# A change to a kernel

A Trainium2 kernel in raw Bass. Each change is traced through the code before it is run; then its result is given, and at the end why.

## The inputs

From the reference program:

~~~python
kernel_name = 'mk_adaln_d1_jaxref_r8_e50d73'
_drawn_inputs = setup_inputs
def setup_inputs(seed: int=0):
    np.random.seed(seed)
    _w = jnp.asarray
    def _L0_attn_setup():
        import jax, jax.numpy as jnp
        import numpy as np
        H, D, R, S, K, EV = (8, 32, 6, 2, 2, 2)
        HID = 256
        DV = D * EV
        KEY_DIM = H * D
        VAL_DIM = KEY_DIM * EV
        key = jax.random.key(seed)
        ks = jax.random.split(key, 9)
        b, t = (2, 128)
        def lin(k, fan_in, shape):
            return jax.random.normal(k, shape, jnp.float32) * fan_in ** (-0.5)
        return {'hidden_states': jax.random.normal(ks[0], (b, t, HID), jnp.float32), 'Wq': lin(ks[1], HID, (HID, KEY_DIM)), 'Wk': lin(ks[2], HID, (HID, KEY_DIM)), 'Wv': lin(ks[3], HID, (HID, VAL_DIM)), 'Wq_exp': lin(ks[4], D, (H, D, D * R)), 'Wk_exp': lin(ks[5], D, (H, D, D * R)), 'Wgate': lin(ks[6], D, (D, R - S)), 'Wg': lin(ks[7], HID, (HID, VAL_DIM)), 'Wo': lin(ks[8], VAL_DIM, (VAL_DIM, HID))}
    _L0_attn_in = _L0_attn_setup()
    def _L0_ffn_setup():
        import jax, jax.numpy as jnp
        import numpy as np
        def ternary_quantize(t, threshold, scale):
            return jnp.where(t > threshold, scale, jnp.where(t < -threshold, -scale, 0.0)).astype(t.dtype)
        key = jax.random.key(seed)
        k1, k2, k3 = jax.random.split(key, 3)
        B, S, D = (4, 512, 256)
        x = jax.random.normal(k1, (B, S, D), dtype=jnp.float32)
        weight = jax.random.normal(k2, (D, D), dtype=jnp.float32) * 0.02
        rram_variation = jax.random.normal(k3, (D, D), dtype=jnp.float32) * 0.05
        return {'x': x, 'weight': weight, 'rram_variation': rram_variation}
    _L0_ffn_in = _L0_ffn_setup()
    _L0_c = _w((lambda *s: np.random.randn(*s).astype(np.float32) * 0.05)(8, 256))
    _L0_wmod = _w((lambda *s: np.random.randn(*s).astype(np.float32) * 0.05)(256, 6 * 256) * 256 ** (-0.5))
    _d = {'L0_attn_hidden_states': _L0_attn_in['hidden_states'], 'L0_attn_Wq': _L0_attn_in['Wq'], 'L0_attn_Wk': _L0_attn_in['Wk'], 'L0_attn_Wv': _L0_attn_in['Wv'], 'L0_attn_Wq_exp': _L0_attn_in['Wq_exp'], 'L0_attn_Wk_exp': _L0_attn_in['Wk_exp'], 'L0_attn_Wgate': _L0_attn_in['Wgate'], 'L0_attn_Wg': _L0_attn_in['Wg'], 'L0_attn_Wo': _L0_attn_in['Wo'], 'L0_ffn_weight': _L0_ffn_in['weight'], 'L0_ffn_rram_variation': _L0_ffn_in['rram_variation'], 'L0_c': _L0_c, 'L0_wmod': _L0_wmod}
    _x0 = _d['L0_attn_hidden_states']
    _d['L0_attn_hidden_states'] = jax.random.normal(jax.random.fold_in(jax.random.key(seed), 1), (8, 512, 256), dtype=_x0.dtype)
    del _x0
    return _d
def setup_inputs(seed=0):
    import zlib
    import numpy as np
    out = dict(_drawn_inputs(seed))
    spreads = {}
    factors = {'L0_attn_Wq': 7.058,
     'L0_attn_Wk': 7.278,
     'L0_attn_Wv': 5.675,
     'L0_attn_Wq_exp': 7.311,
     'L0_attn_Wk_exp': 7.384,
     'L0_attn_Wgate': 8.0,
     'L0_attn_Wg': 5.993,
     'L0_attn_Wo': 5.659,
     'L0_ffn_rram_variation': 8.0}
    for name, (base, spread) in spreads.items():
        noise = np.random.default_rng([zlib.crc32(name.encode()), seed]).standard_normal(out[name].shape)
        drawn = base * np.exp(spread * noise) if base else spread * noise
        out[name] = jnp.asarray(drawn.astype(out[name].dtype))
    for name, factor in factors.items():
        out[name] = (out[name] * factor).astype(out[name].dtype)
    return out
~~~

## The kernel

This version passes the check below. Parts that the changes do not touch are left out, as marked.

~~~python
from contextlib import ExitStack
import numpy as np
import concourse.bass as bass
from concourse import mybir
F32 = mybir.dt.float32
F32R = mybir.dt.float32r
BF16 = mybir.dt.bfloat16
ALU = mybir.AluOpType
ACT = mybir.ActivationFunctionType
X = mybir.AxisListType.X
NB, T, HID = 8, 512, 256
H, D, R, S = 8, 32, 6, 2
NE = R - S
DV = 2 * D
P = 128
QT = T // P
KC = HID // P
VC = H * DV // P
HG = P // D
SLOTS = S + 2
SCALE = float(D) ** -0.5
BIG = 1.0e30
EPS = 1e-5
FLT_MIN = 1.17549435e-38
TH_X, SC_X, TH_W, SC_W = 0.33, 0.5, 0.2, 0.6
STEPS = 2 * QT
MIX_FROM = 3
TILES = H * STEPS
RING = 3
V1 = (H - 2) * DV
KINDS = {
# ... lines 32 to 34 left out
def kind_at(i):
    return {-1: "pre", 0: "first", NB - 1: "last", NB: "tail"}.get(i, "mid")
def mixing(w):
    return (0, w) if w >= 0 else (-1, H + w)
def beside(kind, w, j):
    scores, before, after = KINDS[kind]
# ... lines 41 to 69 left out
AUX = {k: [x for w in range(H) for j in range(STEPS) for x in beside(k, w, j)] for k in KINDS}
ON_DVE = ("g", "lg", "un", "PV", "ao", "ff")
def every(x):
    return True
def by_dve(x):
    return x[0] in ON_DVE
def by_act(x):
    return x[0] not in ON_DVE
def started(i, which):
    n = {k: sum(map(which, a)) for k, a in AUX.items()}
    if isinstance(i, int):
        return sum(n[kind_at(k)] for k in range(-1, i))
    return i * n["mid"] + (n["pre"] + n["first"] - n["mid"])
def nth(i, kind, item, which):
    if item in AUX[kind]:
        a = AUX[kind]
        return started(i, which) + sum(map(which, a[:a.index(item) + 1]))
    old = item[:-1] + (item[-1] + 1,)
    kinds = {kind_at(i - 1)} if isinstance(i, int) else {"first", "mid"}
    left = {sum(map(which, AUX[k][AUX[k].index(old) + 1:])) for k in kinds}
    assert len(left) == 1, (item, kinds)
    return started(i, which) + (-left.pop())
def bank_of(kind, item):
    return (len(AUX[kind]) - AUX[kind].index(item)) % 2
def bank_before(kind, item):
    n = AUX[kind].index(item)
    if n >= 2:
        return AUX[kind][n - 2]
    if kind == "pre":
        return None
    old = AUX["pre" if kind == "first" else "last" if kind == "tail" else "mid"]
    x = old[-1] if bank_of(kind, item) == 1 else old[-2]
    return x[:-1] + (x[-1] - 1,)
def build(nc, x, wq, wk, wv, wq_exp, wk_exp, wgate, wg, wo, ffn_w_t, ffn_r_t, c_t, wmod, ident_in, gates, out):
    ctx = ExitStack()
    with ctx:
        def sb(name, shape, dt=F32):
            return ctx.enter_context(nc.sbuf_tensor(name, shape, dt))
        def sem(name):
            return ctx.enter_context(nc.semaphore(name))
        Wq = sb("Wq", [P, KC, HID])
        Wk = sb("Wk", [P, KC, HID])
        Wv = sb("Wv", [P, KC, H * DV])
        Wg = sb("Wg", [P, KC, H * DV])
        Wo = sb("Wo", [P, VC, HID])
# ... lines 115 to 119 left out
        ident = sb("ident", [P, P])
        identb = sb("identb", [P, P], BF16)
        ones = sb("ones", [P, 1])
        ffnW = sb("ffnW", [P, KC, HID])
        cT = sb("cT", [P, KC, NB])
        siluc = sb("siluc", [P, KC, NB])
        modT = sb("modT", [P, 4 * KC, NB])
        order = sb("order", [P, 1, NE])
# ... lines 128 to 130 left out
        xn = sb("xn", [P, QT, HID])
# ... lines 132 to 142 left out
        G = QT * H
        def small(name, n=NE):
            return sb(name, [P, G, n])
# ... lines 146 to 149 left out
        RW, NM, Z = small("RW", SLOTS), small("NM", SLOTS), small("Z", SLOTS)
        RWn, NMn, Zn = small("RWn", SLOTS), small("NMn", SLOTS), small("Zn", SLOTS)
# ... lines 152 to 157 left out
        QR = sb("QR", [P, 2, 2, T])
        KR = sb("KR", [P, 2, T])
        M = sb("M", [P, 2, 3, T], BF16)
# ... lines 161 to 165 left out
        probs = sb("probs", [P, 2, QT, SLOTS, T])
        AT = sb("AT", [P, 2, QT, T])
        scores = [ctx.enter_context(nc.psum_tensor(f"scores{i}", [P, 2, T], F32)) for i in range(RING)]
        aux = [ctx.enter_context(nc.psum_tensor(f"aux{i}", [P, T], F32)) for i in range(2)]
        wmodF = probs[:, 0, 0:2, :, :].rearrange("p a b c -> p (a b c)")[:, 0:KC * 6 * HID].rearrange(
            "p (k m) -> p k m", k=KC)
        ffnL = probs[:, 1, 0, :, :].rearrange("p b c -> p (b c)")[:, 0:2 * KC * HID].rearrange(
            "p (a k m) -> p a k m", a=2, k=KC)
        ffnA = probs[:, 1, 0, :, :].rearrange("p b c -> p (b c)")[:, 2 * KC * HID:4 * KC * HID].rearrange(
            "p (a k m) -> p a k m", a=2, k=KC)
        ec = gT[:, 0, 0:KC * NB].rearrange("p (k b) -> p k b", k=KC)
        gates_row = probs[0:NB, 0, 1, 2, :].rearrange("b (g c) -> b g c", g=2)
        gates_tmp = probs[0:NB, 0, 1, 3, :].rearrange("b (g c) -> b g c", g=2)
# ... lines 179 to 185 left out
        blocks_loaded = sem("blocks_loaded")
# ... lines 187 to 189 left out
        gates_full = sem("gates_full")
        gates_ready = sem("gates_ready")
        gates_stored = sem("gates_stored")
        gate_loaded = sem("gate_loaded")
        masks_loaded = [sem("masks_loaded_even"), sem("masks_loaded_odd")]
        qk_low = sem("qk_low")
        q_masked = sem("q_masked")
        qk_packed = [sem("qk_packed_even"), sem("qk_packed_odd")]
        weights_loaded = sem("weights_loaded")
        c_exp = sem("c_exp")
        silu_ready = sem("silu_ready")
        consts_ready = sem("consts_ready")
        pro_full = sem("pro_full")
        x_for_norm = sem("x_for_norm")
# ... lines 204 to 219 left out
        bias_ready = sem("bias_ready")
# ... lines 221 to 227 left out
        dve_chain = sem("dve_chain")
        pool_chain = sem("pool_chain")
        pool_passed = sem("pool_passed")
        W_DMAS = 10
        WAIT_W = 16 * W_DMAS
        PACK = 16 * 8
        LOWS = [("q", 0), ("q", 1), ("k", 0), ("k", 1)]
        QKPACK = 16 * 4
        MASKS = 16 * 3
        block = ctx.enter_context(nc.Block())
        def aux_is_full(eng, i, kind, item):
            eng.wait_ge(aux_full, nth(i, kind, item, every))
        def taken(eng, i, kind, item):
            if by_dve(item):
                eng.wait_ge(dve_took, nth(i, kind, item, by_dve))
            else:
                eng.wait_ge(act_took, nth(i, kind, item, by_act))
        def bank(kind, item):
            return aux[bank_of(kind, item)]
        def iterations(eng, body):
            body(-1, "pre")
            body(0, "first")
            with eng.Fori(1, NB - 1) as i:
                body(i, "mid")
            body(NB - 1, "last")
            body(NB, "tail")
        @block.sync
        def _(sp):
            for src, dst in ((wq, Wq), (wk, Wk), (wv, Wv), (wg, Wg), (wo, Wo)):
                sp.dma_start(dst[:], src.rearrange("(k p) m -> p k m", p=P)).then_inc(weights_loaded, 16)
            sp.dma_start(wmodF, wmod.rearrange("(k p) m -> p k m", p=P)).then_inc(weights_loaded, 16)
            for n, src in enumerate((wq_exp, wk_exp)):
                sp.dma_start(raw[:, n], src.rearrange("h d c -> d h c")).then_inc(raw_loaded, 16)
            sp.dma_start(ffnL[:, 0], ffn_w_t.rearrange("(k p) m -> p k m", p=P)).then_inc(weights_loaded, 16)
            sp.dma_start(ffnL[:, 1], ffn_r_t.rearrange("(k p) m -> p k m", p=P)).then_inc(weights_loaded, 16)
            sp.dma_start(cT[:], c_t.rearrange("(k p) m -> p k m", p=P)).then_inc(weights_loaded, 16)
            sp.dma_start(ident[:], ident_in).then_inc(weights_loaded, 16)
            sp.wait_ge(zeroed, 3)
            for g in range(HG):
                sp.dma_start(WgateB[D * g:D * (g + 1), g, :], wgate).then_inc(blocks_loaded, 16)
            sp.wait_ge(low_split, 4)
            for n, (dst_r, dst_s) in enumerate(((WqR, WqS), (WkR, WkS))):
                for src, dst in ((splitR[:, n], dst_r[:]), (splitS[:, n, :, 0::2], dst_s[:, :, 0, :]),
                                 (splitS[:, n, :, 1::2], dst_s[:, :, 2, :])):
                    for part in range(2):
                        for r in range(2):
                            sp.dma_start(dst[2 * D * part + r:2 * D * (part + 1):2].bitcast(F32),
                                         src[:, part].bitcast(F32)).then_inc(blocks_loaded, 16)
            sp.wait_ge(gates_ready, 1)
            sp.dma_start(gates, gates_row.rearrange("b g c -> b (g c)")).then_inc(gates_stored, 16)
            sp.wait_ge(gates_stored, 16)
            def rows_of(a, i):
                return a[bass.ds(i, 1), :, :].rearrange("a (t p) c -> p (a t) c", p=P)
            def load_gate(b, which):
                sp.dma_start(gate[:], gates[bass.ds(b, 1), which * HID:(which + 1) * HID].broadcast_to((P, HID))
                             ).then_inc(gate_loaded, 16)
            def pack_qk(h):
                rows = slice(D * (h % HG), D * (h % HG + 1))
                for n, src in enumerate((qT, kT)):
                    for r in range(2):
                        sp.dma_start(qkpack[2 * D * r:2 * D * (r + 1), h % 2, n, :].bitcast(F32),
                                     src[rows, h // HG, :, :].bitcast(F32)).then_inc(qk_packed[h % 2], 16)
            def body(i, kind):
                scores_, before, after = KINDS[kind]
                if kind == "pre":
                    sp.dma_start(xn[:], rows_of(x, 0)).then_inc(x_for_norm, 16)
                for w in range(H):
                    h = (w + 1) % H
                    rel = (w + 1) // H
                    if (rel == 0 and scores_) or (rel == 1 and after):
                        a = h % 2
                        if a == 0:
                            sp.wait_ge(low_ready, (i + rel) * H + (h + 2))
                        elif w > 0 or kind != "first":
                            sp.wait_ge(scores_full, i * TILES + STEPS * w)
                        for qk, parts in ((0, (0, 0, 1, 1)), (1, (0, 1, 0, 1))):
                            for r, part in enumerate(parts):
                                sp.dma_start(
                                    pack[D * r:D * (r + 1), a, qk, :, :].bitcast(F32),
                                    stage[S * D * a:S * D * (a + 1), qk, part, :].bitcast(F32),
                                ).then_inc(packed[a], 16)
                    if w % 2 == 0:
                        rel, h = (w + 2) // H, (w + 2) % H
                        if (rel == 0 and scores_) or (rel == 1 and after):
                            if rel == 1:
                                sp.wait_ge(qk_low, (i + 1) * (2 * KC) + (1 + LOWS.index(("k", 0))))
                            else:
                                aux_is_full(sp, i, kind, ("qR", w, 0))
                            pack_qk(h)
                            if scores_:
                                aux_is_full(sp, i, kind, ("qR", w + 1, 0))
                            pack_qk(h + 1)
                    if w == 2 and before:
                        taken(sp, i, kind, ("ao", 1, -1))
                        load_gate(i - 1, 1)
                    if w == 4 and kind != "pre" and after:
                        aux_is_full(sp, i, kind, ("ff", 1, -1) if before else ("hT", KC - 1, 0))
                        sp.dma_start(xn[:], rows_of(x, i + 1)).then_inc(x_for_norm, 16)
                    if w == 5 and before:
                        sp.wait_ge(out_ready, i)
                        sp.dma_start(rows_of(out, i - 1), xh[:]).then_inc(out_stored, 16)
                    if w == 5 and scores_:
                        sp.dma_start(xs[:], rows_of(x, i)).then_inc(x_for_sum, 16)
                        load_gate(i, 0)
            iterations(sp, body)
            sp.wait_ge(out_stored, 16 * NB)
        @block.gpsimd
        def _(pool):
            for dst in (WgateB[:], WqS[:, :, 1, :].bitcast(F32), WkS[:, :, 1, :].bitcast(F32)):
                nc.gpsimd.memset(dst, 0.0).then_inc(zeroed, 1)
            nc.gpsimd.memset(halfneg[:], -0.5).then_inc(pool_chain, 1)
            pool.wait_ge(pool_chain, 1)
            def root(b, k):
                pool.wait_ge(eps_ready[k], b + 1)
                nc.gpsimd.tensor_tensor(rstd[:], veps[:], halfneg[:], ALU.pow).then_inc(rstd_ready[k], 1)
            def body(i, kind):
                scores_, before, after = KINDS[kind]
                def low_part(item, dst, high, sem_):
                    if item[0] != "q":
                        taken(pool, i, kind, item)
                    nc.gpsimd.tensor_tensor(dst, dst.bitcast(F32), high.bitcast(F32), ALU.subtract).then_inc(sem_, 1)
                def low_of_qk(name, n):
                    dst = qT if name == "q" else kT
                    low_part((name, n, 1), dst[:, n, 1, :], dst[:, n, 0, :], qk_low)
                def mix_shared(rel, h, t):
                    b = i + rel
                    for s in range(S):
                        e = probs[:, h % 2, t, s, :]
                        last = nc.gpsimd.tensor_scalar(e, e, coef[:, h % 2, t, s:s + 1], 1.0, ALU.mult, ALU.mult)
                    last.then_inc(scaled, 1)
                    pool.wait_ge(scaled, b * (H * QT) + (h * QT + t + 1))
                    nc.gpsimd.tensor_tensor(probs[:, h % 2, t, 0, :], probs[:, h % 2, t, 0, :],
                                            probs[:, h % 2, t, 1, :], ALU.add).then_inc(half_mixed, 1)
                def mask_queries(rel, h):
                    a = h % 2
                    taken(pool, i, kind, ("qR", h, rel))
                    pool.wait_ge(masks_loaded[a], (i + rel) * (MASKS * H // 2) + MASKS * (h // 2 + 1))
                    nc.gpsimd.tensor_tensor(QR[:, a, 1, :], QR[:, a, 0, :], M[:, a, 1, :], ALU.mult).then_inc(q_masked, 1)
                    pool.wait_ge(q_masked, (i + rel) * (2 * H) + (2 * h + 1))
                    nc.gpsimd.tensor_tensor(QR[:, a, 0, :], QR[:, a, 0, :], M[:, a, 0, :], ALU.mult).then_inc(q_masked, 1)
                for w in range(H):
                    nxt, rel = (w + 1) % H, (w + 1) // H
                    prepares = (rel == 0 and scores_) or (rel == 1 and after)
                    if w == 6 and after:
                        aux_is_full(pool, i, kind, ("lg", 1))
                        low_of_qk("q", 0)
                        low_of_qk("q", 1)
                        low_of_qk("k", 0)
                    if prepares and nxt % 2 == 0:
                        for n, name in enumerate(("QS", "KS")):
                            low_part((name, nxt // 2, rel), stage[:, n, 1, :], stage[:, n, 0, :], low_ready)
                    if w == 5 and after:
                        root(i + 1, 0)
                    back, h = mixing(w - 1)
                    mixes = (back == 0 and scores_) or (back == -1 and before)
                    if mixes:
                        pool.wait_ge(coef_ready, (i + back) * H + (h + 1))
                        pool.sem_inc(pool_passed, 1)
                    for t in range(QT):
                        if mixes:
                            mix_shared(back, h, t)
                        if prepares and t == (1 if w < H - 1 else 3):
                            mask_queries(rel, nxt)
                    if w == 2 and before:
                        root(i - 1, 1)
                    if w == 7 and after:
                        low_of_qk("k", 1)
            iterations(pool, body)
        @block.scalar
        def _(act):
            act.wait_ge(weights_loaded, WAIT_W)
            nc.scalar.activation(ec, cT[:], ACT.Exp, scale=-1.0).then_inc(c_exp, 1)
            act.wait_ge(consts_ready, 1)
            def body(i, kind):
                scores_, before, after = KINDS[kind]
                def take(item, dst, func=ACT.Copy, src=None, **kw):
                    aux_is_full(act, i, kind, item)
                    src = bank(kind, item)[:] if src is None else src
                    return nc.scalar.activation(dst, src, func, **kw).then_inc(act_took, 1)
                def load_masks(h):
                    for n in range(3):
                        row = 3 * NE * h + NE * n
                        nc.scalar.dma_start(
                            M[:, h % 2, n, :],
                            ohT[row:row + NE, :].rearrange("e (o t) -> e o t", o=1).broadcast_to((NE, D, T))
                        ).then_inc(masks_loaded[h % 2], 16)
                def high_and_value(item, dst):
                    aux_is_full(act, i, kind, item)
                    nc.scalar.activation(dst[:, 0, :], bank(kind, item)[:], ACT.Copy)
                    take(item, dst[:, 1, :].bitcast(F32))
                for w in range(H):
                    for j in range(STEPS):
                        for item in beside(kind, w, j):
# ... lines 421 to 425 left out
                            elif name in ("q", "k"):
                                if scores_:
                                    for a in range(2):
                                        act.wait_ge(qk_packed[a], (i + 1) * (QKPACK * H // 2))
                                high_and_value(item, (qT if name == "q" else kT)[:, n])
                            elif name == "v":
# ... lines 432 to 458 left out
                        if j == 1 and w < H - 1 and scores_:
                            if w > 0 or before:
                                act.wait_ge(scores_full, i * TILES + STEPS * w)
                            load_masks(w + 1)
                        if after and (w, j) == (6, 2):
                            taken(act, i, kind, ("lg", 1))
                            nc.scalar.activation(ls[:], ls[:], ACT.Exp).then_inc(lexp_ready, 1)
                        if scores_:
                            t, routed = j // 2, j % 2
                            m = w * STEPS + j
                            tile = scores[m % RING]
                            act.wait_ge(bias_ready, i * TILES + (m + 1))
                            if routed == 0 and (w >= 2 or before):
                                rel, h = mixing(w - 2)
# ... lines 473 to 483 left out
        @block.vector
        def _(dve):
            CHAIN = 512
            dve.wait_ge(weights_loaded, WAIT_W)
            nc.vector.tensor_copy(identb[:], ident[:])
            dve.wait_ge(raw_loaded, 32)
            def halves(n):
                return ((splitR[:, n], raw[:, n, :, S * D:R * D]),
                        (splitS[:, n].rearrange("p l h (d e) -> p l h d e", e=S),
                         raw[:, n, :, 0:S * D].rearrange("p h (e d) -> p h d e", e=S)))
# ... lines 494 to 498 left out
            for n in range(2):
                for dst, src in halves(n):
                    nc.vector.tensor_tensor(dst[:, 1], src, dst[:, 0].bitcast(F32), ALU.subtract).then_inc(low_split, 1)
            nc.vector.memset(ones[:], 1.0)
            for e in range(NE):
                nc.vector.memset(order[:, 0, e:e + 1], float(NE - e))
            for a, shared in ((Zn, BIG), (NMn, 0.0)):
                nc.vector.memset(a[:, :, 0:S], shared)
            nc.vector.tensor_scalar(ffnA[:, 0], ffnL[:, 0], TH_W, SC_W, ALU.is_gt, ALU.mult)
            nc.vector.tensor_scalar(ffnA[:, 1], ffnL[:, 0], -TH_W, SC_W, ALU.is_lt, ALU.mult).then_inc(dve_chain, 1)
            dve.wait_ge(dve_chain, 1)
            nc.vector.tensor_tensor(ffnA[:, 0], ffnA[:, 0], ffnA[:, 1], ALU.subtract).then_inc(dve_chain, 1)
            dve.wait_ge(dve_chain, 2)
            nc.vector.tensor_tensor(ffnW[:], ffnA[:, 0], ffnL[:, 1], ALU.add)
            dve.wait_ge(c_exp, 1)
            nc.vector.tensor_scalar(ec, ec, 1.0, None, ALU.add).then_inc(dve_chain, 1)
            dve.wait_ge(dve_chain, 3)
            nc.vector.reciprocal(ec, ec).then_inc(dve_chain, 1)
            dve.wait_ge(dve_chain, 4)
            nc.vector.tensor_tensor(siluc[:], ec, cT[:], ALU.mult).then_inc(silu_ready, 1)
            dve.wait_ge(pro_full, 1)
            mod_ps = aux[0][:, 0:4 * KC * NB].rearrange("p (k b) -> p k b", b=NB)
            for half in range(2):
                s0 = 2 * KC * half
                nc.vector.tensor_copy(modT[:, s0:s0 + KC], mod_ps[:, s0:s0 + KC])
                last = nc.vector.tensor_scalar(modT[:, s0 + KC:s0 + 2 * KC], mod_ps[:, s0 + KC:s0 + 2 * KC],
                                               1.0, None, ALU.add)
            last.then_inc(consts_ready, 1)
            dve.wait_ge(gates_full, 1)
            raw_gates = aux[1][0:NB, :].rearrange("b (g c) -> b g c", g=2)
            nc.vector.tensor_scalar(gates_tmp, raw_gates, 0.0, None, ALU.is_ge)
            nc.vector.tensor_scalar(gates_row, raw_gates, 0.0, None, ALU.is_lt).then_inc(dve_chain, 1)
            dve.wait_ge(dve_chain, 5)
            nc.vector.scalar_tensor_tensor(gates_tmp, raw_gates, 0.25, gates_tmp, ALU.max, ALU.mult)
            nc.vector.scalar_tensor_tensor(gates_row, raw_gates, -0.25, gates_row, ALU.min, ALU.mult).then_inc(dve_chain, 1)
            dve.wait_ge(dve_chain, 6)
            nc.vector.tensor_tensor(gates_row, gates_tmp, gates_row, ALU.add).then_inc(gates_ready, 1)
            dve.wait_ge(gates_ready, 1)
            PRO = 6
            def over_e(a):
                return a[:].rearrange("p (g o) -> p g o", o=1).broadcast_to((P, G, NE))
            def by_tile(a):
                return a.rearrange("p (t h) e -> p t h e", t=QT)
            def body(i, kind):
                scores_, before, after = KINDS[kind]
                count = [0]
                def mark(ins):
                    count[0] += 1
                    ins.then_inc(dve_chain, 1)
                    return count[0]
                def need(n):
                    dve.wait_ge(dve_chain, i * CHAIN + (PRO + CHAIN + n))
                def link(ins):
                    need(mark(ins))
                def statistics(k, rows):
                    for t in range(QT):
                        n = mark(nc.vector.bn_stats(stats[:, t, :], rows[:, t, :]))
                    need(n)
                    nc.vector.tensor_tensor(mv[:, 0], stats[:, :, 1], stats[:, :, 4], ALU.add)
                    nc.vector.tensor_tensor(mv[:, 1], stats[:, :, 1], stats[:, :, 4], ALU.subtract)
                    link(nc.vector.tensor_tensor(mv[:, 2], stats[:, :, 2], stats[:, :, 5], ALU.add))
                    nc.vector.tensor_scalar(mv[:, 0], mv[:, 0], 0.5, None, ALU.mult)
                    nc.vector.tensor_scalar(mv[:, 2], mv[:, 2], 1.0 / HID, EPS, ALU.mult, ALU.add)
                    link(nc.vector.scalar_tensor_tensor(mv[:, 1], mv[:, 1], 0.25, mv[:, 1], ALU.mult, ALU.mult))
                    nc.vector.tensor_tensor(veps[:], mv[:, 1], mv[:, 2], ALU.add).then_inc(eps_ready[k], 1)
                def normalise(b, k, rows, dst):
                    dve.wait_ge(rstd_ready[k], b + 1)
                    for t in range(QT):
                        last = nc.vector.tensor_scalar(dst[:, t, :], rows[:, t, :], mv[:, 0, t:t + 1], rstd[:, t:t + 1],
                                                       ALU.subtract, ALU.mult)
                    last.then_inc(xh_ready[k], 1)
                def first_max(src, top, dst):
                    yield link(nc.vector.tensor_reduce(top[:], src[:], X, ALU.max))
                    yield link(nc.vector.tensor_tensor(eq[:], src[:], over_e(top), ALU.is_equal))
                    yield link(nc.vector.tensor_tensor(eq[:], eq[:], order[:].broadcast_to((P, G, NE)), ALU.mult))
                    yield link(nc.vector.tensor_reduce(r1[0][:], eq[:], X, ALU.max))
                    yield link(nc.vector.tensor_tensor(dst, eq[:], over_e(r1[0]), ALU.is_equal))
                oh0 = rm[:, :, 0, :]
                oh1 = rm[:, :, 1, :]
                def route_scores(b):
                    dve.wait_ge(lexp_ready, b + 1)
                    yield link(nc.vector.tensor_reduce(r1[1][:], ls[:], X, ALU.add))
                    yield link(nc.vector.reciprocal(r1[2][:], r1[1][:]))
                    yield link(nc.vector.tensor_tensor(ls[:], ls[:], over_e(r1[2]), ALU.mult))
                    yield from first_max(ls, r1[3], oh0)
                    yield link(nc.vector.scalar_tensor_tensor(ls[:], oh0, -2.0, ls[:], ALU.mult, ALU.add))
                def route_second():
                    yield from first_max(ls, r1[4], oh1)
                    yield link(nc.vector.scalar_tensor_tensor(r1[5][:], r1[4][:], FLT_MIN, r1[4][:], ALU.is_ge, ALU.mult))
                    yield link(nc.vector.tensor_tensor(r1[6][:], r1[3][:], r1[5][:], ALU.add))
                    yield link(nc.vector.reciprocal(r1[6][:], r1[6][:]))
                    nc.vector.tensor_tensor(r1[3][:], r1[3][:], r1[6][:], ALU.mult)
                    yield link(nc.vector.tensor_tensor(r1[5][:], r1[5][:], r1[6][:], ALU.mult))
                    yield link(nc.vector.scalar_tensor_tensor(r1[7][:], r1[3][:], 1.0, r1[5][:], ALU.add, ALU.add))
                    yield link(nc.vector.reciprocal(r1[7][:], r1[7][:]))
# ... lines 594 to 606 left out
                def route_counts():
                    taken(dve, i, kind, ("un", 1))
                    masked = unmasked[:].rearrange("p (o h) e -> p o h e", o=1).broadcast_to((P, QT, H, NE))
                    for n, oh in enumerate((oh0, oh1)):
                        link(nc.vector.tensor_tensor(by_tile(eq[:]), by_tile(oh), masked, ALU.mult))
                        link(nc.vector.tensor_reduce(NMn[:, :, S + n], eq[:], X, ALU.add))
                    link(nc.vector.tensor_scalar(Zn[:, :, S:SLOTS], NMn[:, :, S:SLOTS], 0.5, BIG, ALU.is_lt, ALU.mult))
                def coefficients(b, h):
                    dve.wait_ge(ez_ready, b * H + (h + 1))
                    cf = coef[:, h % 2]
                    link(nc.vector.tensor_tensor(cf, ez[:, h % 2], by_tile(NM[:])[:, :, h, :], ALU.mult))
                    link(nc.vector.tensor_tensor(cf, cf, den[:, h % 2], ALU.add))
                    link(nc.vector.reciprocal(cf, cf))
                    nc.vector.tensor_tensor(cf, cf, by_tile(RW[:])[:, :, h, :], ALU.mult).then_inc(coef_ready, 1)
                def mix(h, t, s):
                    acc = probs[:, h % 2, t, 0, :]
                    return nc.vector.scalar_tensor_tensor(acc, probs[:, h % 2, t, s, :], coef[:, h % 2, t, s:s + 1],
                                                          acc, ALU.mult, ALU.add)
                def present(rel):
                    return scores_ if rel == 0 else before
                def gated(item, which):
                    dve.wait_ge(gate_loaded, (i - 1) * 32 + (16 * which + 16))
                    aux_is_full(dve, i, kind, item)
                    for r in range(2):
                        last = nc.vector.tensor_tensor(
                            xh[:, 2 * item[1] + r, :], bank(kind, item)[:, r * HID:(r + 1) * HID], gate[:],
                            ALU.mult)
                    last.then_inc(dve_took, 1)
                slot_in = [0]
                def mix_one(w, j):
                    for back, n in ((1, j - MIX_FROM), (2, j - MIX_FROM + STEPS)):
                        rel, h = mixing(w - back)
                        if present(rel) and 0 <= n < STEPS:
                            t = n // 2
                            if n % 2 == 0:
                                dve.wait_ge(half_mixed, (i + rel) * (H * QT) + (h * QT + t + 1))
                                slot_in[0] = mark(mix(h, t, S))
                            else:
                                if (w, j) != (0, 0):
                                    need(slot_in[0])
                                mix(h, t, S + 1).then_inc(mixed, 1)
                for w in range(H):
                    for j in range(STEPS):
# ... lines 650 to 670 left out
                        for item in beside(kind, w, j):
# ... lines 672 to 676 left out
                            elif name == "g":
                                dve.wait_ge(tanh_ready, i * VC + (n + 1))
                                nc.vector.scalar_tensor_tensor(gT[:, n, :], gT[:, n, :], 1.0, bank(kind, item)[:],
                                                               ALU.add, ALU.mult).then_inc(dve_took, 1)
                            elif name == "lg":
                                aux_is_full(dve, i, kind, item)
                                lg_ps = bank(kind, item)[:, 0:G * NE].rearrange("p (g e) -> p g e", e=NE)
                                link(nc.vector.tensor_reduce(r1[0][:], lg_ps, X, ALU.max))
                                nc.vector.tensor_tensor(ls[:], lg_ps, over_e(r1[0]), ALU.subtract).then_inc(dve_took, 1)
                            elif name == "un":
                                aux_is_full(dve, i, kind, item)
                                nc.vector.tensor_scalar(
                                    unmasked[:], bank(kind, item)[:, 0:H * NE].rearrange("p (h e) -> p h e", e=NE),
                                    -1.0, float(T), ALU.mult, ALU.add).then_inc(dve_took, 1)
                            elif name == "ao":
                                gated(item, 0)
                            elif name == "ff":
                                gated(item, 1)
                        if not scores_:
                            mix_one(w, j)
                        if before:
                            if (w, j) == (2, 6):
                                dve.wait_ge(x_for_sum, i * 16)
                                taken(dve, i, kind, ("ao", 1, -1))
# ... lines 701 to 712 left out
                            if (w, j) == (4, 0):
                                need(compared)
                                nc.vector.tensor_tensor(h2, above, h2, ALU.subtract).then_inc(xq_ready, 1)
                            if (w, j) == (4, 7):
                                taken(dve, i, kind, ("ff", 1, -1))
                                nc.vector.tensor_tensor(xh[:], xs[:], xh[:], ALU.add).then_inc(out_ready, 1)
                            if (w, j) == (7, 6):
                                dve.wait_ge(out_stored, i * 16)
                        if after:
                            if (w, j) == (5, 0):
                                dve.wait_ge(x_for_norm, i * 16 + 32)
                                statistics(0, xn)
                            if (w, j) == (5, 2):
# ... lines 726 to 747 left out
        def _(pe):
            def mm(out_, lhs, rhs, start=True, stop=True, **kw):
                return nc.tensor.matmul(out_, lhs, rhs, start=start, stop=stop, **kw)
            pe.wait_ge(silu_ready, 1)
            pe.wait_ge(weights_loaded, WAIT_W)
            for k, at in enumerate((0, 1, 3, 4)):
                for c in range(KC):
                    col = (KC * k + c) * NB
# ... lines 756 to 758 left out
            last.then_inc(pro_full, 1)
            for g, at in enumerate((2, 5)):
                for kc in range(KC):
                    last = mm(aux[1][0:NB, g * HID:(g + 1) * HID], siluc[:, kc, :],
                              wmodF[:, kc, at * HID:(at + 1) * HID], kc == 0, kc == KC - 1)
            last.then_inc(gates_full, 1)
            pe.wait_ge(gates_ready, 1)
            pe.wait_ge(blocks_loaded, 16 * (HG + 24))
            def body(i, kind):
                scores_, before, after = KINDS[kind]
                def qk_is_packed(i, h, rel):
                    pe.wait_ge(qk_packed[h % 2], (i + rel) * (QKPACK * H // 2) + QKPACK * (h // 2 + 1))
                def product(item):
                    name, n, b = item[0], item[1], i + item[-1]
# ... lines 773 to 776 left out
                    if name in ("hT", "h2T"):
                        k = int(name == "h2T")
                        pe.wait_ge(xh_ready[k], b + 1)
                        for t in range(QT):
                            last = mm(ps[:, P * t:P * (t + 1)], (xh if k else xn)[:, t, P * n:P * (n + 1)], ident[:],
# ... lines 782 to 794 left out
                                last = mm(ps[:, P * t:P * (t + 1)], hT[:, kc, P * t:P * (t + 1)], Wv[:, kc, V1:H * DV],
                                          kc == 0, kc == KC - 1)
                    elif name == "lg":
                        taken(pe, i, kind, ("q", KC - 1, 1))
                        for t in range(QT):
                            for c in range(KC):
                                col = (t * H + c * HG) * NE
                                last = mm(ps[:, col:col + HG * NE], qT[:, c, 1, P * t:P * (t + 1)].bitcast(F32),
                                          WgateB[:].rearrange("p h e -> p (h e)"))
                    elif name == "un":
                        pe.wait_ge(kmask_ready, b + 1)
                        for t in range(QT):
                            last = mm(ps[:, 0:H * NE], ones[:].broadcast_to((P, P)),
                                      kmask[:, t * H:(t + 1) * H, :].rearrange("p h e -> p (h e)"), t == 0, t == QT - 1)
                    elif name == "oT":
                        pe.wait_ge(onehot_ready, b + 1)
                        for t in range(QT):
                            last = mm(ps[0:3 * H * NE, P * t:P * (t + 1)],
# ... lines 813 to 823 left out
                    elif name == "AT":
                        t = item[2]
                        pe.wait_ge(mixed, b * (H * QT) + (n * QT + t + 1))
                        for k in range(QT):
                            last = mm(ps[:, P * k:P * (k + 1)], probs[:, n % 2, t, 0, P * k:P * (k + 1)],
# ... lines 829 to 879 left out
def kernel(**inputs):
# ... lines 881 to 891 left out
    args = [nc.dram_tensor(k, a.shape, mybir.dt.from_np(a.dtype), kind="ExternalInput").ap() for k, a in arrays.items()]
    args.append(nc.dram_tensor("gates", (NB, 2 * HID), F32, kind="Internal").ap())
    args.append(nc.dram_tensor("out", (NB, T, HID), F32, kind="ExternalOutput").ap())
# ... lines 895 to 898 left out
~~~

## The check

Each version is built for the chip and then run in the instruction-level simulator with its race detector on. The run must end, and the outputs must be finite and agree with the reference within bounds. A version can fail by a data race, a semaphore race, a deadlock, NaN or inf, wrong values, a read of memory that it has not written, or a refusal by the build. The simulator fills memory that was never written with NaN and refuses most reads of bytes that still belong to an earlier tile.

## Change 1, to the kernel above

~~~diff
--- before.py
+++ after.py
@@ -89,6 +89,10 @@
     left = {sum(map(which, AUX[k][AUX[k].index(old) + 1:])) for k in kinds}
     assert len(left) == 1, (item, kinds)
     return started(i, which) + (-left.pop())
+def latest(kind, *items):
+    if items[0] in AUX[kind]:
+        return max(items, key=AUX[kind].index)
+    return max(items, key=lambda x: AUX["mid"].index(x[:-1] + (x[-1] + 1,)))
 def bank_of(kind, item):
     return (len(AUX[kind]) - AUX[kind].index(item)) % 2
 def bank_before(kind, item):
@@ -195,7 +199,9 @@
         qk_low = sem("qk_low")
         q_masked = sem("q_masked")
         qk_packed = [sem("qk_packed_even"), sem("qk_packed_odd")]
-        weights_loaded = sem("weights_loaded")
+        c_loaded = sem("c_loaded")
+        first_loaded = sem("first_loaded")
+        later_loaded = sem("later_loaded")
         c_exp = sem("c_exp")
         silu_ready = sem("silu_ready")
         consts_ready = sem("consts_ready")
@@ -228,8 +234,7 @@
         dve_chain = sem("dve_chain")
         pool_chain = sem("pool_chain")
         pool_passed = sem("pool_passed")
-        W_DMAS = 10
-        WAIT_W = 16 * W_DMAS
+        FIRST_DMAS, LATER_DMAS = 4, 5
         PACK = 16 * 8
         LOWS = [("q", 0), ("q", 1), ("k", 0), ("k", 1)]
         QKPACK = 16 * 4
@@ -253,18 +258,23 @@
             body(NB, "tail")
         @block.sync
         def _(sp):
-            for src, dst in ((wq, Wq), (wk, Wk), (wv, Wv), (wg, Wg), (wo, Wo)):
-                sp.dma_start(dst[:], src.rearrange("(k p) m -> p k m", p=P)).then_inc(weights_loaded, 16)
-            sp.dma_start(wmodF, wmod.rearrange("(k p) m -> p k m", p=P)).then_inc(weights_loaded, 16)
+            def rows_of(a, i):
+                return a[bass.ds(i, 1), :, :].rearrange("a (t p) c -> p (a t) c", p=P)
+            sp.dma_start(xn[:], rows_of(x, 0)).then_inc(x_for_norm, 16)
+            sp.dma_start(cT[:], c_t.rearrange("(k p) m -> p k m", p=P)).then_inc(c_loaded, 16)
+            sp.dma_start(wmodF, wmod.rearrange("(k p) m -> p k m", p=P)).then_inc(first_loaded, 16)
+            sp.dma_start(ident[:], ident_in).then_inc(first_loaded, 16)
             for n, src in enumerate((wq_exp, wk_exp)):
                 sp.dma_start(raw[:, n], src.rearrange("h d c -> d h c")).then_inc(raw_loaded, 16)
-            sp.dma_start(ffnL[:, 0], ffn_w_t.rearrange("(k p) m -> p k m", p=P)).then_inc(weights_loaded, 16)
-            sp.dma_start(ffnL[:, 1], ffn_r_t.rearrange("(k p) m -> p k m", p=P)).then_inc(weights_loaded, 16)
-            sp.dma_start(cT[:], c_t.rearrange("(k p) m -> p k m", p=P)).then_inc(weights_loaded, 16)
-            sp.dma_start(ident[:], ident_in).then_inc(weights_loaded, 16)
+            for src, dst in ((wq, Wq), (wk, Wk)):
+                sp.dma_start(dst[:], src.rearrange("(k p) m -> p k m", p=P)).then_inc(first_loaded, 16)
             sp.wait_ge(zeroed, 3)
             for g in range(HG):
                 sp.dma_start(WgateB[D * g:D * (g + 1), g, :], wgate).then_inc(blocks_loaded, 16)
+            for src, dst in ((wv, Wv), (wg, Wg), (wo, Wo)):
+                sp.dma_start(dst[:], src.rearrange("(k p) m -> p k m", p=P)).then_inc(later_loaded, 16)
+            for n, src in enumerate((ffn_w_t, ffn_r_t)):
+                sp.dma_start(ffnL[:, n], src.rearrange("(k p) m -> p k m", p=P)).then_inc(later_loaded, 16)
             sp.wait_ge(low_split, 4)
             for n, (dst_r, dst_s) in enumerate(((WqR, WqS), (WkR, WkS))):
                 for src, dst in ((splitR[:, n], dst_r[:]), (splitS[:, n, :, 0::2], dst_s[:, :, 0, :]),
@@ -273,11 +283,6 @@
                         for r in range(2):
                             sp.dma_start(dst[2 * D * part + r:2 * D * (part + 1):2].bitcast(F32),
                                          src[:, part].bitcast(F32)).then_inc(blocks_loaded, 16)
-            sp.wait_ge(gates_ready, 1)
-            sp.dma_start(gates, gates_row.rearrange("b g c -> b (g c)")).then_inc(gates_stored, 16)
-            sp.wait_ge(gates_stored, 16)
-            def rows_of(a, i):
-                return a[bass.ds(i, 1), :, :].rearrange("a (t p) c -> p (a t) c", p=P)
             def load_gate(b, which):
                 sp.dma_start(gate[:], gates[bass.ds(b, 1), which * HID:(which + 1) * HID].broadcast_to((P, HID))
                              ).then_inc(gate_loaded, 16)
@@ -289,8 +294,6 @@
                                      src[rows, h // HG, :, :].bitcast(F32)).then_inc(qk_packed[h % 2], 16)
             def body(i, kind):
                 scores_, before, after = KINDS[kind]
-                if kind == "pre":
-                    sp.dma_start(xn[:], rows_of(x, 0)).then_inc(x_for_norm, 16)
                 for w in range(H):
                     h = (w + 1) % H
                     rel = (w + 1) // H
@@ -312,10 +315,10 @@
                             if rel == 1:
                                 sp.wait_ge(qk_low, (i + 1) * (2 * KC) + (1 + LOWS.index(("k", 0))))
                             else:
-                                aux_is_full(sp, i, kind, ("qR", w, 0))
+                                aux_is_full(sp, i, kind, latest(kind, ("qR", w, 0), ("kR", w, 0), ("KS", w // 2, 0)))
                             pack_qk(h)
                             if scores_:
-                                aux_is_full(sp, i, kind, ("qR", w + 1, 0))
+                                aux_is_full(sp, i, kind, latest(kind, ("qR", w + 1, 0), ("kR", w + 1, 0)))
                             pack_qk(h + 1)
                     if w == 2 and before:
                         taken(sp, i, kind, ("ao", 1, -1))
@@ -329,6 +332,11 @@
                     if w == 5 and scores_:
                         sp.dma_start(xs[:], rows_of(x, i)).then_inc(x_for_sum, 16)
                         load_gate(i, 0)
+                    if kind == "pre" and w == H - 1:
+                        sp.wait_ge(gates_ready, 1)
+                        sp.dma_start(gates, gates_row.rearrange("b g c -> b (g c)")).then_inc(gates_stored, 16)
+                    if kind == "first" and w == 4:
+                        sp.wait_ge(gates_stored, 16)
             iterations(sp, body)
             sp.wait_ge(out_stored, 16 * NB)
         @block.gpsimd
@@ -395,7 +403,7 @@
             iterations(pool, body)
         @block.scalar
         def _(act):
-            act.wait_ge(weights_loaded, WAIT_W)
+            act.wait_ge(c_loaded, 16)
             nc.scalar.activation(ec, cT[:], ACT.Exp, scale=-1.0).then_inc(c_exp, 1)
             act.wait_ge(consts_ready, 1)
             def body(i, kind):
@@ -484,8 +492,17 @@
         @block.vector
         def _(dve):
             CHAIN = 512
-            dve.wait_ge(weights_loaded, WAIT_W)
-            nc.vector.tensor_copy(identb[:], ident[:])
+            dve.wait_ge(c_exp, 1)
+            nc.vector.tensor_scalar(ec, ec, 1.0, None, ALU.add).then_inc(dve_chain, 1)
+            dve.wait_ge(dve_chain, 1)
+            nc.vector.reciprocal(ec, ec).then_inc(dve_chain, 1)
+            dve.wait_ge(dve_chain, 2)
+            nc.vector.tensor_tensor(siluc[:], ec, cT[:], ALU.mult).then_inc(silu_ready, 1)
+            nc.vector.memset(ones[:], 1.0)
+            for e in range(NE):
+                nc.vector.memset(order[:, 0, e:e + 1], float(NE - e))
+            for a, shared in ((Zn, BIG), (NMn, 0.0)):
+                nc.vector.memset(a[:, :, 0:S], shared)
             dve.wait_ge(raw_loaded, 32)
             def halves(n):
                 return ((splitR[:, n], raw[:, n, :, S * D:R * D]),
@@ -499,23 +516,8 @@
             for n in range(2):
                 for dst, src in halves(n):
                     nc.vector.tensor_tensor(dst[:, 1], src, dst[:, 0].bitcast(F32), ALU.subtract).then_inc(low_split, 1)
-            nc.vector.memset(ones[:], 1.0)
-            for e in range(NE):
-                nc.vector.memset(order[:, 0, e:e + 1], float(NE - e))
-            for a, shared in ((Zn, BIG), (NMn, 0.0)):
-                nc.vector.memset(a[:, :, 0:S], shared)
-            nc.vector.tensor_scalar(ffnA[:, 0], ffnL[:, 0], TH_W, SC_W, ALU.is_gt, ALU.mult)
-            nc.vector.tensor_scalar(ffnA[:, 1], ffnL[:, 0], -TH_W, SC_W, ALU.is_lt, ALU.mult).then_inc(dve_chain, 1)
-            dve.wait_ge(dve_chain, 1)
-            nc.vector.tensor_tensor(ffnA[:, 0], ffnA[:, 0], ffnA[:, 1], ALU.subtract).then_inc(dve_chain, 1)
-            dve.wait_ge(dve_chain, 2)
-            nc.vector.tensor_tensor(ffnW[:], ffnA[:, 0], ffnL[:, 1], ALU.add)
-            dve.wait_ge(c_exp, 1)
-            nc.vector.tensor_scalar(ec, ec, 1.0, None, ALU.add).then_inc(dve_chain, 1)
-            dve.wait_ge(dve_chain, 3)
-            nc.vector.reciprocal(ec, ec).then_inc(dve_chain, 1)
-            dve.wait_ge(dve_chain, 4)
-            nc.vector.tensor_tensor(siluc[:], ec, cT[:], ALU.mult).then_inc(silu_ready, 1)
+            dve.wait_ge(first_loaded, 16 * FIRST_DMAS)
+            nc.vector.tensor_copy(identb[:], ident[:])
             dve.wait_ge(pro_full, 1)
             mod_ps = aux[0][:, 0:4 * KC * NB].rearrange("p (k b) -> p k b", b=NB)
             for half in range(2):
@@ -524,17 +526,21 @@
                 last = nc.vector.tensor_scalar(modT[:, s0 + KC:s0 + 2 * KC], mod_ps[:, s0 + KC:s0 + 2 * KC],
                                                1.0, None, ALU.add)
             last.then_inc(consts_ready, 1)
-            dve.wait_ge(gates_full, 1)
-            raw_gates = aux[1][0:NB, :].rearrange("b (g c) -> b g c", g=2)
-            nc.vector.tensor_scalar(gates_tmp, raw_gates, 0.0, None, ALU.is_ge)
-            nc.vector.tensor_scalar(gates_row, raw_gates, 0.0, None, ALU.is_lt).then_inc(dve_chain, 1)
-            dve.wait_ge(dve_chain, 5)
-            nc.vector.scalar_tensor_tensor(gates_tmp, raw_gates, 0.25, gates_tmp, ALU.max, ALU.mult)
-            nc.vector.scalar_tensor_tensor(gates_row, raw_gates, -0.25, gates_row, ALU.min, ALU.mult).then_inc(dve_chain, 1)
-            dve.wait_ge(dve_chain, 6)
-            nc.vector.tensor_tensor(gates_row, gates_tmp, gates_row, ALU.add).then_inc(gates_ready, 1)
-            dve.wait_ge(gates_ready, 1)
-            PRO = 6
+            dve.wait_ge(consts_ready, 1)
+            PRO = 2
+            def gates_and_ffn(link):
+                dve.wait_ge(gates_full, 1)
+                raw_gates = scores[0][0:NB, 0, :].rearrange("b (g c) -> b g c", g=2)
+                nc.vector.tensor_scalar(gates_tmp, raw_gates, 0.0, None, ALU.is_ge)
+                link(nc.vector.tensor_scalar(gates_row, raw_gates, 0.0, None, ALU.is_lt))
+                nc.vector.scalar_tensor_tensor(gates_tmp, raw_gates, 0.25, gates_tmp, ALU.max, ALU.mult)
+                link(nc.vector.scalar_tensor_tensor(gates_row, raw_gates, -0.25, gates_row, ALU.min, ALU.mult))
+                nc.vector.tensor_tensor(gates_row, gates_tmp, gates_row, ALU.add).then_inc(gates_ready, 1)
+                dve.wait_ge(later_loaded, 16 * LATER_DMAS)
+                nc.vector.tensor_scalar(ffnA[:, 0], ffnL[:, 0], TH_W, SC_W, ALU.is_gt, ALU.mult)
+                link(nc.vector.tensor_scalar(ffnA[:, 1], ffnL[:, 0], -TH_W, SC_W, ALU.is_lt, ALU.mult))
+                link(nc.vector.tensor_tensor(ffnA[:, 0], ffnA[:, 0], ffnA[:, 1], ALU.subtract))
+                link(nc.vector.tensor_tensor(ffnW[:], ffnA[:, 0], ffnL[:, 1], ALU.add))
             def over_e(a):
                 return a[:].rearrange("p (g o) -> p g o", o=1).broadcast_to((P, G, NE))
             def by_tile(a):
@@ -694,6 +700,8 @@
                                 gated(item, 1)
                         if not scores_:
                             mix_one(w, j)
+                        if kind == "pre" and (w, j) == (6, 0):
+                            gates_and_ffn(link)
                         if before:
                             if (w, j) == (2, 6):
                                 dve.wait_ge(x_for_sum, i * 16)
@@ -749,7 +757,7 @@
             def mm(out_, lhs, rhs, start=True, stop=True, **kw):
                 return nc.tensor.matmul(out_, lhs, rhs, start=start, stop=stop, **kw)
             pe.wait_ge(silu_ready, 1)
-            pe.wait_ge(weights_loaded, WAIT_W)
+            pe.wait_ge(first_loaded, 16 * FIRST_DMAS)
             for k, at in enumerate((0, 1, 3, 4)):
                 for c in range(KC):
                     col = (KC * k + c) * NB
@@ -759,13 +767,15 @@
             last.then_inc(pro_full, 1)
             for g, at in enumerate((2, 5)):
                 for kc in range(KC):
-                    last = mm(aux[1][0:NB, g * HID:(g + 1) * HID], siluc[:, kc, :],
+                    last = mm(scores[0][0:NB, 0, g * HID:(g + 1) * HID], siluc[:, kc, :],
                               wmodF[:, kc, at * HID:(at + 1) * HID], kc == 0, kc == KC - 1)
             last.then_inc(gates_full, 1)
-            pe.wait_ge(gates_ready, 1)
-            pe.wait_ge(blocks_loaded, 16 * (HG + 24))
+            pe.wait_ge(consts_ready, 1)
             def body(i, kind):
                 scores_, before, after = KINDS[kind]
+                if kind == "first":
+                    pe.wait_ge(gates_ready, 1)
+                    pe.wait_ge(later_loaded, 16 * LATER_DMAS)
                 def qk_is_packed(i, h, rel):
                     pe.wait_ge(qk_packed[h % 2], (i + rel) * (QKPACK * H // 2) + QKPACK * (h // 2 + 1))
                 def product(item):
@@ -795,6 +805,8 @@
                                 last = mm(ps[:, P * t:P * (t + 1)], hT[:, kc, P * t:P * (t + 1)], Wv[:, kc, V1:H * DV],
                                           kc == 0, kc == KC - 1)
                     elif name == "lg":
+                        if kind == "pre":
+                            pe.wait_ge(blocks_loaded, 16 * (HG + 24))
                         taken(pe, i, kind, ("q", KC - 1, 1))
                         for t in range(QT):
                             for c in range(KC):
~~~

### Trace

1. The hunks, in order.
 - `latest(kind, *items)` is a new Python helper that picks the last of several aux items.
 - `weights_loaded` is split into `c_loaded`, `first_loaded` (4 DMAs) and `later_loaded` (5 DMAs). `W_DMAS` and `WAIT_W` go.
 - The sync prologue is reordered: `xn` first, then `cT`, `wmodF`, `ident`, `raw`, `Wq`/`Wk`, `WgateB`, then `Wv`/`Wg`/`Wo`/`ffnL`.
 - The `gates` store and its wait leave the prologue. The store goes to the end of "pre" (w = 7), the wait to "first", w = 4.
 - The two `aux_is_full` waits before `pack_qk` use `latest`.
 - ScalarE waits only for `c_loaded`.
 - The VectorE prologue is reordered. The gate and FFN work becomes `gates_and_ffn`, called in "pre" at (6, 0). `PRO` goes from 6 to 2.
 - Raw gates move from `aux[1]` to `scores[0]`.
 - TensorE waits on `first_loaded`, `consts_ready`, then at "first" on `gates_ready` and `later_loaded`. `blocks_loaded` is awaited at "lg" in "pre".

2. Load counts. `first_loaded` gets wmod, ident, wq, wk: 4 × 16 = 64, the awaited `16 * FIRST_DMAS`. `later_loaded` gets wv, wg, wo and two ffn loads: 80, the awaited value. `c_loaded` has one DMA and a wait of 16. Each wait asks for the full total, as the Trainium skill's DMA page requires before data counts as landed. Counts agree.

3. `cT` and `ec`. ScalarE reads `cT` after `c_loaded` and increments `c_exp`. VectorE reads `cT` for `siluc` after `c_exp`, which follows `c_loaded`. TensorE reads `siluc` after `silu_ready`. VectorE's chain is 1, then 2, matching `PRO = 2`. Nothing is exposed here.

4. `ident` and `identb`. VectorE copies after `wait_ge(first_loaded, 64)`, and `consts_ready` comes from a later VectorE instruction. TensorE waits on `consts_ready` before its bodies. `ones`, `order`, `Zn` and `NMn` are still set before any body.

5. `xn` is loaded at once with `x_for_norm` +16. In "pre", i = -1, the wait of the form `i * 16 + 32` equals 16. The next load is in "first" at w = 4 and brings 32. The numbering is unchanged.

6. PSUM. The gate matmuls write `scores[0][0:NB, 0, ...]` while VectorE reads `aux[0]`, which is a different tensor. VectorE reads `scores[0]` after `gates_full`. The first score matmul there comes in "first", after `pe.wait_ge(gates_ready, 1)`, and `gates_ready` follows the reads of `raw_gates`. The bank is safe.

7. Blocks. 4 WgateB DMAs plus 2 × 3 × 2 × 2 = 24 gives `16 * (HG + 24)`. The wait stands at "lg" in "pre". Whether any item using `WqR` or `Wv` comes before it is decided in `beside`, whose lines are left out. The split views' storage is left out too. Neither is guessed at.

8. Does the later load order deadlock? Sync waits for `zeroed` (three GpSimd memsets) and `low_split` (VectorE after `raw_loaded`). Neither depends on later sync work. VectorE reaches (6, 0) needing `gates_full` and `later_loaded`, both issued without waiting for the bodies. Sync's wait on `gates_ready` at the end of "pre" is met by VectorE at (6, 0). No cycle appears among the printed waits.

9. VectorE's chain in `gates_and_ffn`: five `link` calls use the body's own `count`, so `need` asks for consecutive values. How the body fills up to `CHAIN` is left out. `ffnL` and `ffnA` lie in `probs[:, 1, 0]`. The last `link` covers the `ffnW` write, which reads both. ScalarE's writes in "first" wait on `bias_ready`, which VectorE raises afterwards. That part is ordered.

10. `gates_row` is `probs[0:NB, 0, 1, 2, :]` and `gates_tmp` is `probs[0:NB, 0, 1, 3, :]`. `wmodF` takes floats 0 to 3071 of `probs[:, 0, 0:2]`, while `gates_row` starts at (4 + 2) × 512 = 3072. They do not overlap each other. But `probs[:, 0, 1, 2, :]` is also the routed slot S of an even head, query tile 1. Who reads `gates_row` last? The DMA `sp.dma_start(gates, gates_row...)`, now issued at the end of "pre".

11. The removed block had `sp.wait_ge(gates_stored, 16)` before sync issued the load of `xn`, so everything through the first norm, and hence every score, followed the store's completion. That ordering is gone: `xn` is loaded first. The remaining wait on `gates_stored` is on sync, at the end of w = 4 in "first".

12. Is the overwrite before or after that wait? In "first", i = 0, head 0, t = 1, the routed exponentials belong to `m` = 3, w = 0. The exact ScalarE lines are left out, but `mix(h, t, S)` reads `probs[:, h % 2, t, s, :]` with s = 2, so head 0 must fill that slot. Its printed wait is `bias_ready` ≥ 4. The mixing wait is guarded by `w >= 2 or before`, false here.

13. Could sync reach w = 4 first? At w = 2 (h = 3, odd) sync does `wait_ge(scores_full, i * TILES + STEPS * w)`, that is 16. With `RING` = 3, sixteen filled score tiles need the early tiles already consumed by ScalarE. So head 0's tile 3 is written before sync ever waits on `gates_stored`; that wait cannot order it.

14. Is there any other edge? The head 0 `packed[0]` DMAs are issued before the store in "pre", w = 7, so their completion says nothing about it. The head 1 packing in "first" w = 0 is issued after it, but the DMA page states that queue position does not order completion, and head 0 does not wait for that packing anyway. `gates_ready` precedes the store. TensorE's new waits concern `gates_ready` and `later_loaded`, not the store. Nothing joins the store's read to ScalarE's write.

15. The DRAM side of `gates`: stored in "pre", first loaded at "first" w = 5 by `load_gate(i, 0)`, after the w = 4 wait. This is ordered, so the new wait covers the DRAM bytes but not the SBUF source.

16. `latest` takes the later of the qR, kR and KS uses before `qkpack` is overwritten, which is no weaker than before.

17. Weighing. The firm finding is the unordered pair: the DMA read of `gates_row` and ScalarE's write to the same `probs` bytes in "first", w = 0. Data values would probably survive, because the store is short, but the race detector needs an ordering and none is printed. Left-out aliasing and the item order are lesser doubts. The forecast is a data race.

Verdict before the run: it fails with a data race (chance of passing: 17 in 100).

### Result

The version failed with a data race.

~~~text
RaceCondition: Single-core race (core 0)
WRITE(probs) without proper synchronization with prior op READ(probs) that updates gates_stored to 16, but this WRITE only waited on gates_stored >= 0. The prior op is SDMA packets on HWDGE queue of SP (qSPDynamicHW) engines 0,1,2,3,4,5,6,7 (#57 on engine 0).
Prior Instruction I-114 :  SP DMACopy wait:S[gates_ready]>=1 out=[dt.float32@gates_set:[[512, 8], [1, 512]]] in=[dt.float32@probs_set+3072:[[16384, 8], [1, 512]]] queue=qSPDynamicHW mode=Copy oob_is_err=True cce_op=AluOpType.bypass single_packet=False ant_dge_precooked=True  update:S[gates_stored]+=16
Current Instruction I-1415 : ACT Activation wait:S[bias_ready]>=4 out=[dt.float32@probs_set+3072:[[16384, 128], [1, 512]], dt.float32@den_set+6:[[32, 128], [1, 1]]] in=[dt.float32@scores0_set:[[1024, 128], [1, 512]], dt.float32@bias_set+6:[[32, 128], [1, 1]], 0.1767766952966369, 0] func=ActivationFunctionType.Exp 
~~~

## Trying a fix

Step 14 found this fault. The prior READ is the SP store of `gates_row` at probs offset 3072; the WRITE is ScalarE's exponential for `m` = 3, waiting for `bias_ready` >= 4. ScalarE needs `gates_stored` >= 16 there; sync's wait at w = 4 cannot supply it.

~~~diff
--- before.py
+++ after.py
@@ -476,4 +476,6 @@
                             m = w * STEPS + j
                             tile = scores[m % RING]
+                            if kind == "first" and m == 3:
+                                act.wait_ge(gates_stored, 16)
                             act.wait_ge(bias_ready, i * TILES + (m + 1))
                             if routed == 0 and (w >= 2 or before):
~~~

The full count of 16 is reached only when the store has finished reading, and ScalarE's later writes follow in its queue. Sync issues the store right after the head 0 packs of "pre", needing only `gates_ready`, so no printed cycle arises. No count changes. The main risk is a second race hidden behind this one, in `qkpack` or in storage whose lines are left out. Chance of passing: 84 in 100.

The patched version passed the check.

The patched version passed, though it was not run on a chip. The patch cures the fault: ScalarE now takes the full `gates_stored` count before the write at `m` = 3, and the exponentials of the three earlier score tiles in "first" may still overlap the store. Sync's wait at w = 4 stays for the DRAM side. The no-cycle reading holds in the simulator. That the write falls at `m` = 3 rests on the message, since ScalarE's write lines are left out.

## Why change 1 failed

The deciding rule is from the Trainium skill's DMA page: only the full completion count shows that a DMA has finished, and here the engine that reuses the source bytes has to follow that count. Before the change, sync's prologue wait stood ahead of the `xn` load, so every score followed the store. On a chip the store could send exponentials as gates; how often is not run.

The trace in hindsight. The forecast was right. Steps 10 to 14 decided it.

Steps 12 and 13 rested on left-out ScalarE and TensorE lines; the message confirms the write in step 12, its wait and its score tensor (3 mod 3 = 0). Step 9 took the raiser of `bias_ready` on trust. Step 17's "probably survive" is a guess, not run.

The patched version passes, so the doubts of steps 7 and 9 about item order and chain counting did not lead to a failure in the simulator.

To carry over. When a DMA store out of reused scratch is moved later, list what the old completion wait ordered, and check that the engine that next writes the source bytes, not only the engine that later loads the destination, follows the full completion count.
